# A change to a kernel

A Trainium2 kernel in raw Bass. Each change is traced through the code before it is run; then its result is given, and at the end why.

## The inputs

From the reference program:

~~~python
kernel_name = 'mk_metaformer_d4_conv_nhwc384_r4_c60a18'
~~~

The reference program's inputs, by name, type and shape:

~~~text
x: float32 [16, 16, 16, 96]
L0_conv_Wqkv: float32 [96, 288]
L0_conv_bqkv: float32 [288]
L0_conv_Wm: float32 [96, 96]
L0_conv_bm: float32 [96]
L0_conv_rel_table: float32 [49, 3]
L0_ffn_W1: float32 [384, 96]
L0_ffn_b1: float32 [384]
L0_ffn_W2: float32 [96, 384]
L0_ffn_b2: float32 [96]
L1_conv_w_qkv: float32 [96, 288]
L1_conv_w_out: float32 [96, 96]
L1_conv_b_out: float32 [96]
L1_ffn_gate_w: float32 [96, 4]
L1_ffn_gate_b: float32 [4]
L1_ffn_w1: float32 [4, 96, 384]
L1_ffn_b1: float32 [4, 384]
L1_ffn_w2: float32 [4, 384, 96]
L1_ffn_b2: float32 [4, 96]
L2_conv_w_pw1: float32 [96, 192]
L2_conv_star_scale: float32 [1]
L2_conv_star_bias: float32 [1]
L2_conv_w1: float32 [2, 8, 24, 24]
L2_conv_b1: float32 [2, 8, 24]
L2_conv_w2: float32 [2, 8, 24, 24]
L2_conv_b2: float32 [2, 8, 24]
L2_conv_w_pw2: float32 [192, 96]
L2_ffn_gate_w: float32 [96, 4]
L2_ffn_gate_b: float32 [4]
L2_ffn_w1: float32 [4, 96, 384]
L2_ffn_b1: float32 [4, 384]
L2_ffn_w2: float32 [4, 384, 96]
L2_ffn_b2: float32 [4, 96]
L3_conv_pwconv1_w: float32 [96, 192]
L3_conv_act1_scale: float32 [1]
L3_conv_act1_bias: float32 [1]
L3_conv_fc1_w: float32 [96, 24]
L3_conv_mlp_scale: float32 [1]
L3_conv_mlp_bias: float32 [1]
L3_conv_fc2_w: float32 [24, 768]
L3_conv_complex_weights: float32 [14, 8, 4, 2]
L3_conv_pwconv2_w: float32 [192, 96]
L3_ffn_gate_w: float32 [96, 4]
L3_ffn_gate_b: float32 [4]
L3_ffn_w1: float32 [4, 96, 384]
L3_ffn_b1: float32 [4, 384]
L3_ffn_w2: float32 [4, 384, 96]
L3_ffn_b2: float32 [4, 96]
~~~

## The kernel

This version passes the check below. Parts that the changes do not touch are left out, as marked.

~~~python
import numpy as np
import concourse.bass as bass
from concourse import mybir
from contextlib import ExitStack
F32 = mybir.dt.float32
F32R = mybir.dt.float32r
ALU = mybir.AluOpType
ACT = mybir.ActivationFunctionType
AX = mybir.AxisListType
P = 128
IMGS, HW, C = 16, 16, 96
TOK = IMGS * HW * HW
TILES = TOK // P
GT = 4
GROUPS = TILES // GT
GTOK = GT * P
HEADS, DH = 3, 32
QSCALE = DH ** -0.5
HID, EXP = 384, 4
# ... lines 20 to 31 left out
FG = 5
# ... lines 33 to 36 left out
def program(nc, a, out):
    ctx = ExitStack()
    with ctx:
        def sb(name, shape, dt=F32):
            return ctx.enter_context(nc.sbuf_tensor(name, shape, dt))
        def sem(name):
            return ctx.enter_context(nc.semaphore(name))
        PS = ctx.enter_context(nc.psum_tensor("PS", [P, 8, 512], F32))
        def bank(i, n=512, rows=P):
            return PS[0:rows, i, 0:n]
        TB = bank(7, 512, C)
        GP = PS[:, 4, EXP * C:EXP * C + GT * 2 * EXP]
        X = sb("X", [P, TILES * C])
        ident = sb("ident", [P, P])
# ... lines 51 to 64 left out
        onesf = sb("onesf", [P, P])
# ... lines 66 to 69 left out
        BI = sb("BI", [P, HEADS, 32])
        bm0 = sb("bm0", [P, 32])
        bm1 = sb("bm1", [P, 32])
        qT = sb("qT", [P, GTOK])
        V = sb("V", [P, GT, C])
        SC = sb("SC", [P, GT * HEADS * 64])
        mx = sb("mx", [P, HEADS * GT])
        PF = sb("PF", [P, HEADS, GT, P])
        PT = sb("PT", [P, HEADS, GTOK])
        sm = sb("sm", [P, HEADS * GT])
        rc = sb("rc", [P, HEADS * GT])
        OT = sb("OT", [C + 1, GTOK])
# ... lines 82 to 88 left out
        gsum2 = sb("gsum2", [P, 8])
        sg2 = sb("sg2", [P, CH * C])
        gmean = sb("gmean", [P, 16])
# ... lines 92 to 116 left out
        H = [sb(f"H{i}", [P, CK, GTOK]) for i in range(2)]
# ... lines 118 to 137 left out
        BL, BK, BR = 8, 24, 32
# ... lines 139 to 141 left out
        hflat = [H[i][:, :, :].rearrange("p a b -> p (a b)") for i in range(2)]
        WID = (2 * P, MED)
        R, HH = ([hflat[0][:, o:o + GT * w].rearrange("p (t m) -> p t m", t=GT) for w in WID] for o in (0, 1024))
        XP = [hflat[0][:, o:o + 1152].rearrange("p (c i r n) -> p c i r n", c=2, i=2, r=2) for o in (2048, 3200)]
        O1 = hflat[0][:, 4352:4352 + 1152].rearrange("p (q n) -> p q n", q=4)
        Z = hflat[1][:, 4608:4608 + 1152].rearrange("p (c i r n) -> p c i r n", c=2, i=2, r=2)
        CL = hflat[1][:, 0:1152].rearrange("p (c n) -> p c n", c=2)
        ZX = hflat[1][:, 1152:2304].rearrange("p (c n) -> p c n", c=2)
        XF = [hflat[0][0:C, o:o + 1024].rearrange("p (c r i f) -> p c r i f", c=2, r=2, i=2) for o in (2048, 3200)]
        HA = hflat[0][:, 4352:4352 + GT * MED].rearrange("p (t m) -> p t m", t=GT)
# ... lines 152 to 162 stand in the diff
        RB = sb("RB", [112, 3, 2 * HF])
        CW = Y2[0:NF].rearrange("p t c -> p (t c)")[:, 0:8 * HF]
        CWS = sb("CWS", [P, 8 * HF], F32R)
        fc1 = sb("fc1", [C, 24])
        fc2 = sb("fc2", [24, NF * MED])
# ... lines 168 to 182 left out
        ms_p, ms_v, ones_v, split_v = (sem(n) for n in ("ms_p", "ms_v", "ones_v", "split_v"))
        bias_pe, bias_v = sem("bias_pe"), sem("bias_v")
        wt_pe, wt_v, wm_s = sem("wt_pe"), sem("wt_v"), sem("wm_s")
        st_v, ag_p, xn_p = (sem(n) for n in ("st_v", "ag_p", "xn_p"))
        tp_pe, hi_a, lo_v, xt_used = (sem(n) for n in ("tp_pe", "hi_a", "lo_v", "xt_used"))
        xu = [sem(f"x_updated{i}") for i in range(8)]
        q_pe, k_pe, q_a, k_a, v_a, s_pe, sc_r, sc_a, mx_v, sub_v, exp_a = (
            sem(n) for n in ("q_pe", "k_pe", "q_a", "k_a", "v_a", "s_pe", "sc_r", "sc_a", "mx_v", "sub_v", "exp_a"))
        ptp_pe, pt_a, pt_v, tr_v, pv_pe, sum_v, rcp_v, nrm_v, ot_a, wo_pe = (
            sem(n) for n in ("ptp_pe", "pt_a", "pt_v", "tr_v", "pv_pe", "sum_v", "rcp_v", "nrm_v", "ot_a", "wo_pe"))
        ft_pe, fh_a, fl_v, fu_pe, y1_a, ab_v, gm1_v, gm2_v, g1_pe, g2_pe = (
            sem(n) for n in ("ft_pe", "fh_a", "fl_v", "fu_pe", "y1_a", "ab_v", "gm1_v", "gm2_v", "g1_pe", "g2_pe"))
        qs1_v, qs2_v = sem("qs1_v"), sem("qs2_v")
        fst_v, fag_p, fxn_p = (sem(n) for n in ("fst_v", "fag_p", "fxn_p"))
# ... lines 197 to 232 left out
        def has(g, n, least=0, most=GROUPS - 1):
            return not isinstance(g, int) or least <= g + n <= most
        HALF = (slice(0, P // 2), slice(P // 2, P))
        def after(eng, s, value):
            if not (isinstance(value, int) and value <= 0):
# ... lines 238 to 244 stand in the diff
        def moe_walk(eng, body):
            walk(eng, body, -1, 1, 4, GROUPS - 1)
        def mixer_walk(eng, body, first):
            walk(eng, body, first, 1, 4, GROUPS)
        def opening(g):
            return isinstance(g, int) and g == -1
        def closing(g, phase):
            return isinstance(g, int) and g == GROUPS - 1 and phase < 7
# ... lines 253 to 265 left out
        def _(sp):
            with nc.allow_non_contiguous_dma(reason="small weights"):
# ... lines 268 to 296 left out
                for _ in range(1):
# ... lines 298 to 302 left out
                        sp.dma_start(B2[x][:].rearrange("p e d -> p (e d)"),
                                     a[nx + "_b2"].rearrange("e d -> (e d)").partition_broadcast(P))\
                            .then_inc(wmoe, 16)
                        sp.dma_start(M2[x][:], a[nx + "_w2"].rearrange("e (c p) d -> p (e c) d", p=P)).then_inc(wmoe, 16)
                    sp.dma_start(tie[:], a["k_tie"]).then_inc(wfft, 16)
# ... lines 308 to 314 stand in the diff
                            sp.dma_start(PWr[l][:].rearrange("i (b k) -> i b k", b=BL)[:, :, 0:BK],
                                         a[f"{nc_}_{w}"].rearrange("i (b k) -> i b k", b=BL)).then_inc(wfft, 16)
                            for b in range(4):
                                sp.dma_start(PO[l][b * BR:b * BR + BK, :, :],
# ... lines 319 to 326 left out
                    for k in range(2):
                        for r in range(2):
                            for h in range(2):
                                rows = slice(64 * h + BR * k, 64 * h + BR * k + BK)
# ... lines 331 to 336 left out
                    for k in range(2):
                        for r in range(2):
                            for o in range(2):
                                rows, cols = (slice(64 * x + BR * k, 64 * x + BR * k + BK) for x in (r, o))
# ... lines 341 to 350 left out
                sp.wait_ge(wt_v, 7)
# ... lines 352 to 365 left out
            for g in range(GROUPS):
                sp.wait_ge(xu[7], g + 1)
                sp.dma_start(out[g * GTOK:(g + 1) * GTOK, :].rearrange("(i p) c -> p i c", p=P),
                             X[:, g * GT * C:(g + 1) * GT * C].rearrange("p (i c) -> p i c", c=C)).then_inc(stored, 16)
            sp.wait_ge(stored, 16 * GROUPS)
        @block.gpsimd
        def _(pool):
            pool.memset(half[:], -0.5).then_inc(ms_p, 1)
            pool.memset(euler[:], EULER).then_inc(ms_p, 1)
            pool.memset(quarter[:], 0.25).then_inc(ms_p, 1)
            pool.wait_ge(ms_p, 3)
            def normalise(m, eps, n, have, part, x, xn, turned, done):
                def rows(v):
# ... lines 379 to 383 left out
                pool.tensor_tensor(m2[:, 0:n], stats[:, 0:n, 2], stats[:, 0:n, 5], ALU.add).then_inc(part, 1)
# ... lines 385 to 387 left out
                pool.tensor_scalar(m2[:, 0:n], m2[:, 0:n], 1.0 / C, eps, ALU.mult, ALU.add).then_inc(part, 1)
                pool.wait_ge(part, 6 * m + 2)
                pool.tensor_tensor(ve[:, 0:n], mdif[:, 0:n], quarter[:, 0:n], ALU.mult).then_inc(part, 1)
                after(pool, turned, m)
                pool.tensor_tensor(xn, x, rows(mean), ALU.subtract).then_inc(part, 1)
                pool.wait_ge(part, 6 * m + 3)
                pool.tensor_tensor(ve[:, 0:n], ve[:, 0:n], m2[:, 0:n], ALU.add).then_inc(part, 1)
# ... lines 395 to 397 left out
                pool.tensor_tensor(xn, xn, rows(rs), ALU.mult).then_inc(done, 1)
# ... lines 399 to 406 left out
            def moe(phase, k, e):
                def body(g, p):
# ... lines 409 to 411 left out
                    if has(g, 0):
                        pool.wait_ge(gate_v, NGV * b + NGV)
                        after(pool, xu[phase], g)
                        pool.tensor_tensor(GB, G[:].unsqueeze(3).to_broadcast([P, GT, EXP, C]),
                                           B2[e][:].unsqueeze(1).to_broadcast([P, GT, EXP, C]), ALU.mult).then_inc(gb_p, 1)
                        pool.wait_ge(gb_p, n + 1)
                        pool.tensor_tensor(GB[:, :, 0:2, :], GB[:, :, 0:2, :], GB[:, :, 2:4, :], ALU.add).then_inc(gb_p, 1)
                        pool.wait_ge(gb_p, n + 2)
                        pool.tensor_tensor(GB[:, :, 0, :], GB[:, :, 0, :], GB[:, :, 1, :], ALU.add).then_inc(gb_p, 1)
# ... lines 421 to 424 left out
                    if has(g, 0):
# ... lines 426 to 428 left out
                        pool.tensor_tensor(x, x, GB[:, :, 0, :], ALU.add).then_inc(xu[phase], 1)
                moe_walk(pool, body)
            def mixer2(g, p):
                if has(g, 3, 2, PREPS[4]):
                    prep(4, 3, g + 3)
                if has(g, 0):
                    after(pool, o_v, 2 * g)
                    for c in range(2):
                        pool.wait_ge(z_a, 4 * g + 2 * c + 2)
                        pool.tensor_tensor(ZX[:, c, :], Z[:, c].rearrange("p i r n -> p (i r n)"),
                                           XP[p][:, c].rearrange("p i r n -> p (i r n)"), ALU.add).then_inc(zx_p, 1)
            def mixer3(g, p):
                def sums(order):
                    for n in order:
# ... lines 443 to 446 left out
                        for r in range(2):
                            ins = pool.tensor_tensor(o[:, :, r, :], MA[:, j, r, :].rearrange("p (e n) -> p e n", e=2),
                                                     MB[:, j, 1 - r, :].rearrange("p (e n) -> p e n", e=2), ALU.add)
# ... lines 450 to 452 left out
                if has(g, 3, 2, PREPS[6]):
                    prep(6, 5, g + 3)
                if has(g, 0):
                    sums((2, 3))
# ... lines 457 to 465 stand in the diff
            pool.memset(PWr[0][:], 0.0).then_inc(ms_p, 1)
            pool.memset(PF[:], 0.0).then_inc(ms_p, 1)
            attention(0, 0)
            for q in range(FG):
                normalise(q, EPS_T, FT, fst_v, fag_p, X[:, q * FT * C:(q + 1) * FT * C], FX, ft_pe, fxn_p)
# ... lines 471 to 480 left out
        def _(act):
            with nc.allow_non_contiguous_dma(reason="small weights"):
                act.dma_start(ident[:], a["k_ident"]).then_inc(watt, 16)
                act.dma_start(raw[0:C, 0:3 * C], a["L0_conv_Wqkv"]).then_inc(watt, 16)
                act.wait_ge(ms_v, 1)
# ... lines 486 to 495 left out
            def prep_hi(m, p, ups=None):
# ... lines 497 to 501 left out
                act.activation(XH[p][0:C, :], TB, ACT.Copy).then_inc(hi_a, 1)
# ... lines 503 to 506 left out
            def attention(phase, ka):
                bs = 32 if ka == 0 else 64
                def body(g, p):
# ... lines 510 to 512 left out
                    if has(g, 0) and ka == 1:
                        after(act, pv_pe, n)
                        for h in range(HEADS):
                            act.wait_ge(ptp_pe, 3 * g + h + 1)
                            act.activation(PT[:, h, :], bank(h), ACT.Copy).then_inc(pt_a, 1)
                    if has(g, 1):
                        act.wait_ge(sub_v, n + 2)
                        act.activation(SC[:, 0:GT * HEADS * bs], SC[:, 0:GT * HEADS * bs], ACT.Exp).then_inc(exp_a, 1)
# ... lines 521 to 539 stand in the diff
            prep_hi(0, 0)
            prep_hi(1, 1)
            attention(0, 0)
            for q in range(-1, FG):
                if 0 <= q + 1 < FG:
# ... lines 545 to 552 left out
                if 0 <= q + 1 < FG:
                    for c in range(CH):
                        act.wait_ge(cl_v, 3 * (q + 1) + c + 1)
                        after(act, fd_pe, 2 * (q + 1))
                        act.activation(YH[:, c, :], Y1[(q + 1) % 2][:, c, :], ACT.Gelu, scale=qs[:, 0:1]).then_inc(ge_a, 1)
# ... lines 558 to 560 left out
            def moe(phase, k, e):
                def gelus(b, p, lo, hi):
                    for c in GELUS[lo:hi]:
                        act.wait_ge(up_pe, CK * b + c + 1)
                        after(act, dn_pe, 4 * b - 4)
                        act.activation(H[p][:, c, :], bank(UB[c]), ACT.Gelu, bias=B1[e][:, c:c + 1]).then_inc(gelu_a, 1)
# ... lines 567 to 589 left out
            def mix_relu(kc, k, g):
# ... lines 591 to 594 left out
                for i in range(2):
                    if i == 1:
                        act.wait_ge(xt_used, 8 * k + g + 2)
                    ts = slice(2 * i, 2 * i + 2)
                    act.activation(R[kc][:, ts, :], bank(h_bank(kc, g, i), 2 * WID[kc]).rearrange("p (t m) -> p t m", t=2), ACT.Relu)\
                       .then_inc(r_a, 1)
            def mix_star(g, i):
                ts = slice(2 * i, 2 * i + 2)
                act.wait_ge(r_a, 2 * (8 + g + 1) + i + 1)
                act.activation(R[1][:, ts, :], R[1][:, ts, :], ACT.Square).then_inc(sq_a, 1)
# ... lines 605 to 608 left out
            def mix_square(g):
                for i in range(2):
                    ts = slice(2 * i, 2 * i + 2)
                    act.wait_ge(r_a, 2 * (g + 1) + i + 1)
                    act.activation(R[0][:, ts, :], R[0][:, ts, :], ACT.Square).then_inc(sq2_a, 1)
            def mix_spectrum(g, p):
                for n, j in enumerate(BY_IMAGE):
# ... lines 616 to 618 left out
                    act.activation(XP[1 - p][:, c, i, :, :], bank(dft_bank(g, j), 2 * FR).rearrange("p (r n) -> p r n", r=2), ACT.Copy,
                                   scale=SBc[0][:, 0:1]).then_inc(dc_a, 1)
# ... lines 621 to 628 left out
            def mix_out(kc, g):
# ... lines 630 to 632 left out
                act.activation(PF3, PS[:, PBK, 0:4 * C].rearrange("p (i n) -> p i n", i=2), ACT.Copy).then_inc(ps_a, 2)
            def mixer2(g, p):
# ... lines 635 to 638 left out
                if has(g, 0):
                    for j in range(4):
                        act.wait_ge(m1_pe, 4 * g + j + 1)
                        after(act, m2_pe, 4 * g)
                        act.activation(O1[:, j, :], bank(B1B[j], 2 * FR), ACT.Relu, bias=BB[0][:, j:j + 1]).then_inc(o1_a, 1)
# ... lines 644 to 655 left out
            def routing_relu(i, n=2):
                w = n // 2
                act.wait_ge(f1_pe, i + w)
                act.activation(hr[:, 0:n], TB[0:24, 0:n], ACT.Relu, scale=1.0 / (HW * HW)).then_inc(rt_a, w)
# ... lines 660 to 672 left out
            def complex_weights():
                for j in range(4):
                    act.wait_ge(cw_pe, j + 1)
                    act.activation(CW[:, 2 * j * HF:2 * (j + 1) * HF], bank(CWB[j], 2 * HF, NF), ACT.Copy,
                                   scale=-1.0 if j == 3 else 1.0).then_inc(cw_a, 1)
# ... lines 678 to 703 left out
        def _(dve):
            for i in range(3):
                dve.memset(GBr[i][:, EXP:], 0.0)
            dve.memset(raw[C:P, :], 0.0).then_inc(ms_v, 1)
            def halves(hi, lo, src, count):
                dve.tensor_copy(hi, src).then_inc(split_v, 1)
                dve.wait_ge(split_v, count + 1)
                dve.tensor_tensor(lo, src, hi.bitcast(F32), ALU.subtract).then_inc(split_v, 1)
            def prep_stats(m, n, prev, this):
                if isinstance(n, int) and n >= GROUPS:
                    dve.wait_ge(this, n - GROUPS + 1)
# ... lines 715 to 723 left out
            def prep_lo(m, p, pool=None):
                dve.wait_ge(hi_a, m + 1)
                dve.tensor_tensor(XL[p][0:C, :], TB, XH[p][0:C, :].bitcast(F32), ALU.subtract).then_inc(lo_v, 1)
                if pool is not None:
                    after(dve, f1_pe, pool - 1)
                    dve.tensor_reduce(pl[:, p, :], TB.rearrange("p (i n) -> p i n", i=2), AX.X, ALU.add).then_inc(pool_v, 1)
# ... lines 730 to 736 left out
            def ffn_lo(q):
                dve.wait_ge(fh_a, q + 1)
                dve.tensor_tensor(FL[0:C, :].rearrange("p (u n) -> p u n", u=2), PS[0:C, FT_BANKS[min(q, 1)], 0:3 * P],
                                  FH[0:C, :].bitcast(F32).rearrange("p (u n) -> p u n", u=2), ALU.subtract)\
                   .then_inc(fl_v, 1)
            def first_max(q, j):
                dve.wait_ge(y1_a, 6 * q + j + 1)
                dve.tensor_reduce(am[:, 0, j:j + 1], Y1[q % 2][:, j // 2, (j % 2) * 3 * P:(j % 2 + 1) * 3 * P],
                                  AX.X, ALU.max, apply_absolute_value=True).then_inc(ab_v, 1)
            def attention(phase, ka, prev):
                bs = 32 if ka == 0 else 64
                scv = SC[:, 0:GT * HEADS * bs].rearrange("p (u j) -> p u j", j=bs)
                sct = SC[:, 0:GT * HEADS * bs].rearrange("p (t h j) -> p t h j", t=GT, h=HEADS)
                scu = SC[:, 0:GT * HEADS * bs].rearrange("p (a v j) -> p a v j", a=2, j=bs)
                S = scores(ka).rearrange("p u t h j -> p u (t h) j")
                upd = xu[phase]
                def body(g, p):
                    n, m = 8 * ka + g, 8 * ka + g
                    if has(g, 3, 2, PREPS[phase]):
                        prep_stats(m + 3, g + 3, prev, upd)
                    if has(g, 2, 2, PREPS[phase]):
# ... lines 758 to 779 stand in the diff
                    if has(g, 1):
                        dve.wait_ge(exp_a, n + 2)
                        dve.tensor_reduce(sm[:], scv, AX.X, ALU.add).then_inc(sum_v, 1)
                        dve.wait_ge(sum_v, n + 2)
                        dve.reciprocal(rc[:], sm[:]).then_inc(rcp_v, 1)
                        dve.wait_ge(rcp_v, n + 2)
                        if ka == 1:
                            after(dve, ptp_pe, 3 * g + 3)
                            for q in range(P // bs):
                                rows = slice(q * bs, (q + 1) * bs)
                                ins = dve.tensor_tensor(PF[rows, :, :, rows].rearrange("p h t j -> p t h j"), sct[rows],
                                                        rc[rows].rearrange("p (t h) -> p t h", h=HEADS).unsqueeze(3)
                                                        .to_broadcast([bs, GT, HEADS, bs]), ALU.mult)
                            ins.then_inc(nrm_v, 1)
                        else:
                            dve.tensor_tensor(scv, scv, rc[:].unsqueeze(2).to_broadcast([P, HEADS * GT, bs]), ALU.mult)\
# ... lines 796 to 806 stand in the diff
                            dve.wait_ge(xu[0], 2)
                            ffn_stats(0)
                        if g == 6:
                            ffn_lo(0)
                            ffn_stats(1)
                            expert_weights(0)
                        if g == GROUPS - 1:
                            for j in range(6):
                                first_max(0, j)
                    if ka == 1 and isinstance(g, int) and g == GROUPS:
                        mixer_weights()
                        expert_weights(1)
                attention_walk(dve, body)
            prep_stats(0, 0, (x_first, 16), None)
# ... lines 821 to 827 stand in the diff
            for i in range(2):
                ins = dve.memset(XH[i][C:C + 1, :].bitcast(F32), 1.0)
            ins.then_inc(ones_v, 1)
            prep_stats(1, 1, (x_first, 16), None)
            dve.wait_ge(watt, 16 * 12)
            for w in range(2):
                halves(WAh[w][:], WAl[w][:], raw[:, w * 3 * C:(w + 1) * 3 * C], 2 * w)
# ... lines 835 to 841 stand in the diff
            for k in range(2):
                cols = slice(16 * k, 16 * k + 16)
                ins = dve.tensor_tensor(BI[:, :, cols], bp, bm0[:, cols].unsqueeze(1).to_broadcast([P, HEADS, 16]), ALU.mult)
            ins.then_inc(bias_v, 1)
# ... lines 846 to 851 stand in the diff
            dve.wait_ge(wt_pe, 2)
            dve.tensor_copy(w2t[:], bank(2, CH * C).rearrange("p (c o) -> p c o", c=CH)).then_inc(wt_v, 1)
            dve.wait_ge(wt_v, 2)
            dve.tensor_reduce(gsum[0:C, 0:FG], w1t[:, 0:FG * gs1].rearrange("p (g n) -> p g n", g=FG), AX.X, ALU.add)
            dve.tensor_reduce(gsum2[:, 0:FG], w2t[:, :, 0:FG * gs2].rearrange("p c (g n) -> p g c n", g=FG), AX.XY, ALU.add)\
               .then_inc(wt_v, 1)
            dve.memset(W1B[:].bitcast(F32), 0.0)
# ... lines 859 to 865 stand in the diff
                c1, c2 = slice(g * gs1, (g + 1) * gs1), slice(g * gs2, (g + 1) * gs2)
                dve.tensor_scalar(sg[0:C, c1], w1t[:, c1], gmean[0:C, g:g + 1], None, ALU.is_lt)
                ins = dve.tensor_scalar(s2[:, :, c2], w2t[:, :, c2], gmean[:, 8 + g:9 + g], None, ALU.is_lt)
            ins.then_inc(wt_v, 1)
            dve.wait_ge(wt_v, 6)
            for g in range(FG):
                c1, c2 = slice(g * gs1, (g + 1) * gs1), slice(g * gs2, (g + 1) * gs2)
                dve.scalar_tensor_tensor(W1B[0:C, c1], w1t[:, c1], gmean[0:C, g:g + 1], sg[0:C, c1], ALU.is_gt, ALU.subtract)
                ins = dve.scalar_tensor_tensor(W2B[:, :, c2], w2t[:, :, c2], gmean[:, 8 + g:9 + g], s2[:, :, c2],
                                               ALU.is_gt, ALU.subtract)
            ins.then_inc(wt_v, 1)
# ... lines 877 to 882 left out
            def zero_rows(e, buffers):
                dve.wait_ge(dn_pe, 4 * GROUPS * (e + 1))
# ... lines 885 to 887 left out
            def mixer_weights():
# ... lines 889 to 892 left out
                dve.wait_ge(wfft, 16 * NWFFT)
                for i in range(2):
                    halves(PWh[i][:], PWl[i][:], PWr[i][:], MW + 3 * i)
                    w = BW1[:, :, 1, 0:64] if i == 0 else BW[1][64:P, :, 0:64]
# ... lines 897 to 906 stand in the diff
                dve.wait_ge(qs2_v, 3 * r + 1)
                dve.reciprocal(qr[:, 1:2], qe[:, 1:2])
                dve.tensor_scalar(ql[:, 1, 0:1], qe[:, 1:2], QCLIP / QB, None, ALU.mult)
                dve.tensor_scalar(ql[:, 1, 1:2], qe[:, 1:2], -QCLIP / QB, None, ALU.mult).then_inc(qs2_v, 1)
                dve.wait_ge(qs2_v, 3 * r + 2)
                dve.tensor_scalar(qs[:, 1:2], qr[:, 1:2], QB, None, ALU.mult).then_inc(qs2_v, 1)
            for q in range(-1, FG + 1):
                r, first, output = q - 1, 0 <= q + 1 < FG, 0 <= q < FG
                for j in range(6):
                    if 0 < q + 1 < FG:
                        first_max(q + 1, j)
                    if r >= 0 and j == 2:
                        dve.wait_ge(g2_pe, 2 * r + 1)
                        dve.tensor_reduce(gmx[:, 1:2], PS[0:1, 7, 256:256 + P], AX.X, ALU.max).then_inc(gm2_v, 1)
                    if r >= 0 and j == 4:
                        second_scale(r)
                if first:
                    dve.wait_ge(ab_v, 6 * (q + 2))
                    dve.tensor_reduce(am1[:, 0:1], am[:, 0, :], AX.X, ALU.max).then_inc(gm1_v, 1)
                if r >= 0:
# ... lines 927 to 929 left out
                    dve.scalar_tensor_tensor(x6(r), Y2[:], qs[:, 1:2], x6(r), ALU.mult, ALU.add).then_inc(xu[1], 1)
                if q + 3 < FG:
                    ffn_stats(q + 3)
                if first:
                    dve.wait_ge(g1_pe, 2 * (q + 1) + 1)
                    dve.tensor_reduce(gmx[:, 0:1], PS[0:1, 7, 0:P], AX.X, ALU.max).then_inc(gm1_v, 1)
                    dve.wait_ge(g1_pe, 2 * (q + 1) + 2)
                    dve.tensor_scalar(qe[:, 0:1], PS[:, 7, P:P + 1], QEPS, None, ALU.add).then_inc(qs1_v, 1)
# ... lines 938 to 940 left out
                    dve.tensor_scalar(ql[:, 0, 1:2], qe[:, 0:1], -QCLIP / QB, None, ALU.mult).then_inc(qs1_v, 1)
                    dve.wait_ge(qs1_v, 3 * (q + 1) + 2)
                    after(dve, ge_a, 3 * (q + 1))
                    dve.tensor_scalar(qs[:, 0:1], qr[:, 0:1], QB, None, ALU.mult).then_inc(qs1_v, 1)
# ... lines 945 to 949 left out
                if output:
                    after(dve, xu[1], q)
                    for u in range(2):
                        dve.wait_ge(fd_pe, 2 * q + u + 1)
                        dve.tensor_tensor(Y2[:, 3 * u:3 * u + 3, :], bank(3 + u, 3 * C).rearrange("p (t c) -> p t c", t=3),
                                          b2bc[:].unsqueeze(1).to_broadcast([P, 3, C]), ALU.add).then_inc(y2_v, 1)
                    dve.wait_ge(y2_v, 3 * q + 2)
                    dve.tensor_reduce(am1[:, 1:2], Y2[:], AX.XY, ALU.max, apply_absolute_value=True).then_inc(gm2_v, 1)
                if FG - 2 <= q < FG:
                    dve.wait_ge(fxn_p, FG)
# ... lines 960 to 963 left out
            def gating_head(b, m, b_layer):
                dve.wait_ge(xt_used, m + 1)
                dve.tensor_tensor(gs[:], GP.rearrange("p (t e) -> p t e", t=GT),
                                  GBr[b_layer][:].unsqueeze(1).to_broadcast([P, GT, 2 * EXP]), ALU.add).then_inc(gate_v, 1)
                dve.wait_ge(gate_v, NGV * b + 1)
                sc = gs[:, :, 0:EXP]
                dve.tensor_tensor(sc, sc, gs[:, :, EXP:], ALU.add).then_inc(gate_v, 1)
                dve.wait_ge(gate_v, NGV * b + 2)
                dve.tensor_reduce(smx[:], sc, AX.X, ALU.max).then_inc(gate_v, 1)
                dve.wait_ge(gate_v, NGV * b + 3)
                dve.tensor_tensor(dl[:], sc, smx[:].unsqueeze(2).to_broadcast([P, GT, EXP]), ALU.subtract).then_inc(gate_v, 1)
            def gating_tail(b):
# ... lines 976 to 980 left out
                dve.tensor_reduce(s0[:], ex[:], AX.X, ALU.add).then_inc(gate_v, 1)
# ... lines 982 to 986 left out
                dve.tensor_tensor(cg[:], cg[:], ce[:], ALU.add).then_inc(gate_v, 1)
                dve.wait_ge(gate_v, NGV * b + 7)
                dve.tensor_reduce(rk[:], cg[:], AX.X, ALU.add).then_inc(gate_v, 1)
                dve.wait_ge(gate_v, NGV * b + 8)
                dve.scalar_tensor_tensor(me[:], rk[:], 2.0, ex[:], ALU.is_lt, ALU.mult).then_inc(gate_v, 1)
                dve.wait_ge(gate_v, NGV * b + 9)
                dve.tensor_reduce(s1[:], me[:], AX.X, ALU.add).then_inc(gate_v, 1)
                dve.wait_ge(gate_v, NGV * b + 10)
                dve.scalar_tensor_tensor(s1[:], s0[:], 1e-9, s1[:], ALU.mult, ALU.add).then_inc(gate_v, 1)
# ... lines 996 to 998 left out
                dve.tensor_tensor(G[:], me[:], s0[:].unsqueeze(2).to_broadcast([P, GT, EXP]), ALU.mult).then_inc(gate_v, 1)
# ... lines 1000 to 1094 left out
            def routing_star(i, n=2):
                w = n // 2
                dve.wait_ge(rt_a, 2 * i + 2 * w)
                dve.tensor_scalar(hh[:, 0:n], hq[:, 0:n], msb[:, 0:1], msb[:, 1:2], ALU.mult, ALU.add).then_inc(rt_v, w)
            def routing_max(i, n=2):
# ... lines 1100 to 1102 left out
                dve.tensor_reduce(lmx[:, :, 0:n], L.rearrange("p f c i -> p c i f"), AX.X, ALU.max).then_inc(rt_v, w)
# ... lines 1104 to 1106 left out
            def routing_norm(i, n=2):
                w = n // 2
                dve.wait_ge(le_a, i + w)
                dve.tensor_reduce(lsum[:, :, 0:n], le[:, :, :, 0:n].rearrange("p f c i -> p c i f"), AX.X, ALU.add).then_inc(rt_v, w)
# ... lines 1111 to 1114 left out
                dve.tensor_tensor(RTm[:, :, 0:n, :].rearrange("p c i f -> p f c i"), le[:, :, :, 0:n],
                                  lrc[:, :, 0:n].unsqueeze(1).to_broadcast([C, NF, 2, n]), ALU.mult).then_inc(rt_m, w)
            def routing_out(i, p):
                dve.wait_ge(rt_h, i + 1)
                dve.tensor_tensor(RT[p][32:32 + NF, :, :].rearrange("p q c -> p (q c)"), bank(route_bank(i), 4 * C, NF),
                                  RT[p][0:NF, :, :].rearrange("p q c -> p (q c)").bitcast(F32), ALU.subtract).then_inc(rt_x, 1)
            def complex_weights():
# ... lines 1122 to 1126 left out
                dve.tensor_tensor(CWS[64:64 + NF, :], CW[:], CWS[0:NF, :].bitcast(F32), ALU.subtract).then_inc(cw_v, 1)
# ... lines 1128 to 1130 left out
            def mixer3(g, p):
                m = 40 + g
                prep = has(g, 2, 2, PREPS[6])
                def products(order):
                    for n in order:
# ... lines 1136 to 1141 left out
                        dve.tensor_tensor(MA[:, j, :, :], XF[p][:, c, :, i, :], W[:, 0], ALU.mult).then_inc(prod_v, 1)
                        dve.tensor_tensor(MB[:, j, :, :], XF[p][:, c, :, i, :], W[:, 1], ALU.mult).then_inc(prod_v, 1)
# ... lines 1144 to 1170 left out
        def _(pe):
            def three(o, wh, wl, xh, xl):
                pe.matmul(o, wh, xh, start=True, stop=False)
                pe.matmul(o, wh, xl, start=False, stop=False)
                return pe.matmul(o, wl, xh, start=False, stop=True)
            def prep_turn(m, windows=False, extra=None):
# ... lines 1177 to 1180 left out
                for t in range(GT):
                    o = TB[:, t * P:(t + 1) * P]
                    if windows:
                        o = o.rearrange("p (h r c) -> p r h c", h=2, r=8)
                    ins = pe.transpose(o, XN[:, t, :], ident[:])
                ins.then_inc(tp_pe, 1)
# ... lines 1187 to 1193 stand in the diff
                after(pe, fl_v, q)
                for t in range(FT):
                    ins = pe.transpose(PS[0:C, FT_BANKS[min(q, 1)].start + t // 3, (t % 3) * P:(t % 3 + 1) * P], FX[:, t, :], ident[:])
                ins.then_inc(ft_pe, 1)
            def ffn_up(q, j):
                c, u = j // 2, j % 2
                if j == 0:
                    pe.wait_ge(fl_v, q + 1)
                after(pe, y1_a, 6 * q + j - 2)
                w, us = W1B[:, c * P:(c + 1) * P], slice(u * 3 * P, (u + 1) * 3 * P)
                pe.matmul(bank(j % 3, 3 * P), w, FH[:, us], start=True, stop=False)
                pe.matmul(bank(j % 3, 3 * P), w, FL[:, us], start=False, stop=True).then_inc(fu_pe, 1)
            def attention(phase, ka):
                wh, wl = WAh[ka], WAl[ka]
                bs = 32 if ka == 0 else 64
                def body(g, p):
                    n, m = 8 * ka + g, 8 * ka + g
                    more = has(g, 1)
                    if ka == 0 and isinstance(g, int) and g == GROUPS - 1:
                        pe.wait_ge(q_a, GROUPS)
                        pe.wait_ge(k_a, GROUPS)
                        ffn_turn(0)
                    if more:
                        pe.wait_ge(q_a, n + 2)
# ... lines 1218 to 1223 stand in the diff
                                ins = pe.matmul(scores(ka)[rows, t // 2, t % 2], qT[:, ts], kT[:, :, ts], start=True, stop=True)
                        ins.then_inc(s_pe, 1)
                    if has(g, 0):
                        pe.wait_ge(v_a, n + 1)
                        if ka == 1:
                            pe.wait_ge(nrm_v, n + 1)
                            pe.wait_ge(q_a, n + 2 if more else n + 1)
                            pe.wait_ge(k_a, n + 2 if more else n + 1)
                            for h in range(HEADS):
# ... lines 1233 to 1235 left out
                        else:
                            pe.wait_ge(tr_v, g + 1)
                    if has(g, -1):
                        if not has(g, 0):
                            pe.wait_ge(xu[phase], g - 1)
                        pe.wait_ge(ot_a, n)
                        for t in range(GT):
                            for rows in HALF:
                                ins = pe.matmul(PS[rows, 6, t * C:(t + 1) * C], OT[:, t * P + rows.start:t * P + rows.stop],
                                                WM[ka][:], start=True, stop=True)
                        ins.then_inc(wo_pe, 1)
# ... lines 1247 to 1279 stand in the diff
            pe.wait_ge(watt, 16 * 12)
            prep_turn(0)
            for j in range(16):
                ins = pe.matmul(PS[:, 0, j * HEADS:(j + 1) * HEADS], EH[:, j, :], rel[:], start=True, stop=True)
            ins.then_inc(bias_pe, 1)
            prep_turn(1)
            pe.wait_ge(wffn, 16 * 4)
            for c in range(CH):
                ins = pe.transpose(PS[0:C, 1, c * P:(c + 1) * P], w1raw[:, c, :], ident[:])
            ins.then_inc(wt_pe, 1)
            for c in range(CH):
                ins = pe.transpose(PS[:, 2, c * C:(c + 1) * C], w2raw[:, c * P:(c + 1) * P], ident[0:C, 0:C])
            ins.then_inc(wt_pe, 1)
            pe.wait_ge(split_v, 4)
            pe.wait_ge(bias_v, 2)
            pe.wait_ge(wt_v, 1)
            pe.wait_ge(ms_v, 3)
            pe.wait_ge(ones_v, 1)
            attention(0, 0)
            pe.wait_ge(xu[0], GROUPS)
# ... lines 1300 to 1307 left out
            def second_max(r):
                pe.wait_ge(gm2_v, 2 * r + 1)
                pe.wait_ge(qs1_v, 3 * min(r + 1, FG - 1) + 1)
                pe.transpose(PS[0:1, 7, 256:256 + P], am1[:, 1:2], ident[:]).then_inc(g2_pe, 1)
            def second_scale(r):
                pe.wait_ge(gm2_v, 2 * r + 2)
                pe.matmul(PS[:, 7, 384:385], onesf[0:1, :], gmx[:, 1:2], start=True, stop=True).then_inc(g2_pe, 1)
            for q in range(-1, FG + 1):
# ... lines 1316 to 1325 left out
                if 0 <= q + 1 < FG:
                    pe.wait_ge(gm1_v, 2 * (q + 1) + 1)
                    after(pe, qs2_v, 3 * (q - 1) + 1)
                    pe.transpose(PS[0:1, 7, 0:P], am1[:, 0:1], ident[:]).then_inc(g1_pe, 1)
# ... lines 1330 to 1333 left out
                if 0 <= q + 1 < FG:
                    pe.wait_ge(gm1_v, 2 * (q + 1) + 2)
                    pe.matmul(PS[:, 7, P:P + 1], onesf[0:1, :], gmx[:, 0:1], start=True, stop=True).then_inc(g1_pe, 1)
# ... lines 1337 to 1339 left out
            pe.wait_ge(qs2_v, 3 * (FG - 1) + 1)
# ... lines 1341 to 1343 left out
            def moe(phase, k, e, busy):
                def up(b, p, lo, hi, turned=None):
                    for c in range(lo, hi):
                        if isinstance(b, int) and b == 8 * e:
                            if c == busy:
                                pe.wait_ge(xu[phase - 1], GROUPS)
                            if c == 5:
                                pe.wait_ge(lo_v, 8 * k + 2)
                        if c == 11 and turned is not None:
                            pe.wait_ge(lo_v, turned)
                            if phase == 5 and isinstance(b, int) and b - 8 * e + 1 >= GROUPS:
                                pe.wait_ge(pool_v, b - 8 * e + 2 - GROUPS)
# ... lines 1356 to 1360 left out
                    for c in range(lo, hi):
                        rows, cs = slice(c % 3 * 32, c % 3 * 32 + 32), slice(c * P, (c + 1) * P)
                        pe.matmul(bank(UB[c]), M1h[e][rows, cs], XL[p][rows, :], start=False, stop=True).then_inc(up_pe, 1)
                def gate(b, p):
                    after(pe, gate_v, NGV * b - NGV + 1)
                    for t in range(GT):
                        ts, o = slice(t * P, (t + 1) * P), 2 * t * EXP
# ... lines 1368 to 1370 left out
                def down(b, g, p, t):
                    Y = bank(4 + t % 2, EXP * C)
                    if t == 0:
                        if isinstance(g, int) and g == 0:
                            pe.wait_ge(xu[phase - 1], GROUPS)
# ... lines 1376 to 1430 left out
            def mix_h(kc, k, g, p):
                m = 8 * k + g
                pe.wait_ge(lo_v, m + 2)
                for t in range(GT):
                    ts = slice(t * P, (t + 1) * P)
# ... lines 1436 to 1478 left out
            def first_mlp(g, p):
                for c in range(2):
                    for r in range(2):
                        for h in range(2):
                            rows = slice(64 * h, 64 * h + 64)
# ... lines 1484 to 1552 left out
            def mixer3(g, p):
                def weights(order):
# ... lines 1555 to 1656 left out
    both = np.stack([inv2, inv2 * np.array([1, -1])[:, None, None]], 0)
# ... lines 1658 to 1671 left out
~~~

## The check

Each version is built for the chip and then run in the instruction-level simulator with its race detector on. The run must end, and the outputs must be finite and agree with the reference within bounds. A version can fail by a data race, a semaphore race, a deadlock, NaN or inf, wrong values, a read of memory that it has not written, or a refusal by the build. The simulator fills memory that was never written with NaN and refuses most reads of bytes that still belong to an earlier tile.

## Change 1, to the kernel above

~~~diff
--- before.py
+++ after.py
@@ -152,11 +152,12 @@
         OF = [hflat[1][:, o:o + 1024].rearrange("p (c i n) -> p c i n", c=2, i=2) for o in (2304, 3840)]
         PF3 = hflat[1][:, 3456:3456 + 384].rearrange("p (i n) -> p i n", i=2)
         OU = hflat[1][:, 2304:2304 + 1152].rearrange("p (c i r n) -> p c i r n", c=2, i=2, r=2)
-        PA = [hflat[1][:, o:o + HEADS * GTOK].rearrange("p (h t) -> p h t", h=HEADS) for o in (3072, 4608)]
+        PA = [hflat[1][:, o:o + GT * HEADS * 32] for o in (3072, 3456)]
         kT = hflat[0][:, 4608:4608 + HEADS * GTOK].rearrange("p (h t) -> p h t", h=HEADS)
         Y1 = [hflat[1][:, o:o + CH * FT * P].rearrange("p (c n) -> p c n", c=CH) for o in (0, CH * FT * P)]
         FX = hflat[0][:, CH * FT * P:CH * FT * P + FT * C].rearrange("p (t c) -> p t c", t=FT)
         FT_BANKS = (slice(0, 2), slice(5, 7))
+        KB, VB = (4, 1), (6, 2)
         YH = hflat[0][:, 0:CH * FT * P].rearrange("p (c n) -> p c n", c=CH)
         EH = hflat[0][0:49, 0:16 * P].rearrange("p (j n) -> p j n", j=16)
         cwx = sb("cwx", [112, 2 * NF])
@@ -238,7 +239,7 @@
                 eng.wait_ge(s, value)
         def scores(ka):
             if ka == 0:
-                return PS[:, 3:4, 0:GT * HEADS * 32].rearrange("p b (u t h j) -> p (b u) t h j", u=2, t=2, h=HEADS)
+                return PS[:, 5:6, 0:GT * HEADS * 32].rearrange("p b (u t h j) -> p (b u) t h j", u=2, t=2, h=HEADS)
             return PS[:, 3:5, 0:2 * HEADS * 64].rearrange("p u (t h j) -> p u t h j", t=2, h=HEADS)
         def attention_walk(eng, body):
             walk(eng, body, -2, 1, 4, GROUPS)
@@ -308,7 +309,7 @@
                     sp.dma_start(FDFT[:], a["k_dft"]).then_inc(wfft, 16)
                     sp.dma_start(GDFT[:], a["k_idft"]).then_inc(wfft, 16)
                     sp.dma_start(RB[:], a["k_bicubic"]).then_inc(wfft, 16)
-                    sp.wait_ge(ms_p, 5)
+                    sp.wait_ge(ms_p, 4)
                     for l, (w, nc_) in enumerate((("w_pw1", "L2_conv"), ("pwconv1_w", "L3_conv"))):
                         w2 = a["L2_conv_w_pw2" if l == 0 else "L3_conv_pwconv2_w"]
                         if l == 0:
@@ -457,9 +458,6 @@
             prep(0, 0, 0)
             prep(0, 0, 1)
             for i in range(2):
-                ins = pool.memset(PA[i], 0.0)
-            ins.then_inc(ms_p, 1)
-            for i in range(2):
                 pool.memset(BW[i][:], 0.0)
                 pool.memset(BB[i][:], 0.0)
             pool.memset(PO[0][:], 0.0)
@@ -521,19 +519,27 @@
                     if has(g, 0):
                         act.wait_ge(pv_pe, n + 1)
                         after(act, wo_pe, n)
-                        act.activation(OT[0:C, :], bank(5, 512, C), ACT.Copy).then_inc(ot_a, 1)
+                        if ka == 1:
+                            act.activation(OT[0:C, :], bank(5, 512, C), ACT.Copy).then_inc(ot_a, 1)
+                        else:
+                            act.activation(OT[0:C, :].rearrange("c (t q j) -> c q t j", t=GT, q=4),
+                                           PS[0:C, 0:4, 0:GTOK // 4].rearrange("c q (t j) -> c q t j", t=GT), ACT.Copy).then_inc(ot_a, 1)
                     if has(g, 2):
-                        act.wait_ge(q_pe, n + 3)
                         after(act, s_pe, n + 2)
-                        act.activation(qT[0:C, :], bank(0, 512, C), ACT.Copy, scale=QSCALE).then_inc(q_a, 1)
+                        if ka == 1:
+                            act.wait_ge(q_pe, n + 3)
+                            act.activation(qT[0:C, :], bank(0, 512, C), ACT.Copy, scale=QSCALE).then_inc(q_a, 1)
                         act.wait_ge(k_pe, n + 3)
                         for h in range(HEADS):
                             rows = slice(h * DH, (h + 1) * DH)
-                            ins = act.activation(kT[rows, h, :], PS[rows, 1, :], ACT.Copy)
+                            ins = act.activation(kT[rows, h, :], PS[rows, KB[ka], :], ACT.Copy)
                         ins.then_inc(k_a, 1)
+                        if ka == 0:
+                            act.wait_ge(q_pe, n + 3)
+                            act.activation(qT[0:C, :], bank(0, 512, C), ACT.Copy, scale=QSCALE).then_inc(q_a, 1)
                     if has(g, 1):
                         act.wait_ge(xt_used, m + 2)
-                        act.activation(V[:].rearrange("p t c -> p (t c)"), bank(2, GT * C), ACT.Copy).then_inc(v_a, 1)
+                        act.activation(V[:].rearrange("p t c -> p (t c)"), bank(VB[ka], GT * C), ACT.Copy).then_inc(v_a, 1)
                     if has(g, 3, 2, PREPS[phase]):
                         prep_hi(m + 3, 1 - p)
                 attention_walk(act, body)
@@ -758,22 +764,14 @@
                         prep_lo(m + 2, p)
                     if has(g, 1):
                         dve.wait_ge(s_pe, n + 2)
+                        dve.tensor_reduce(mx[:].rearrange("p (u v) -> p u v", u=2), S, AX.X, ALU.max).then_inc(mx_v, 1)
+                        dve.wait_ge(mx_v, n + 2)
                         if ka == 0:
                             after(dve, tr_v, g + 1)
-                            dve.tensor_tensor(sct, scores(0).rearrange("p u t h j -> p (u t) h j"),
-                                              BI[:].unsqueeze(1).to_broadcast([P, GT, HEADS, bs]), ALU.add).then_inc(sc_r, 1)
-                            dve.wait_ge(sc_r, n + 2)
-                            dve.tensor_reduce(mx[:], scv, AX.X, ALU.max).then_inc(mx_v, 1)
-                        else:
-                            dve.tensor_reduce(mx[:].rearrange("p (u v) -> p u v", u=2), S, AX.X, ALU.max).then_inc(mx_v, 1)
-                        dve.wait_ge(mx_v, n + 2)
-                        if ka == 0:
-                            dve.tensor_tensor(scv, scv, mx[:].unsqueeze(2).to_broadcast([P, HEADS * GT, bs]), ALU.subtract)\
-                               .then_inc(sub_v, 1)
                         else:
                             after(dve, nrm_v, n + 1)
-                            dve.tensor_tensor(scu, S, mx[:].rearrange("p (u v) -> p u v", u=2).unsqueeze(3)
-                                              .to_broadcast([P, 2, GT * HEADS // 2, bs]), ALU.subtract).then_inc(sub_v, 1)
+                        dve.tensor_tensor(scu, S, mx[:].rearrange("p (u v) -> p u v", u=2).unsqueeze(3)
+                                          .to_broadcast([P, 2, GT * HEADS // 2, bs]), ALU.subtract).then_inc(sub_v, 1)
                     if has(g, -1):
                         dve.wait_ge(wo_pe, n)
                         dve.tensor_tensor(xg(g - 1), xg(g - 1), bank(6, GT * C), ALU.add).then_inc(upd, 1)
@@ -796,11 +794,7 @@
                                .then_inc(nrm_v, 1)
                             dve.wait_ge(nrm_v, n + 2)
                             after(dve, pv_pe, g)
-                            for q in range(P // bs):
-                                rows = slice(q * bs, (q + 1) * bs)
-                                ins = dve.transpose(PA[1 - p][rows, :, :].rearrange("p h (t j) -> p t h j", t=GT)[:, :, :, rows],
-                                                    sct[rows])
-                            ins.then_inc(tr_v, 1)
+                            dve.transpose(PA[1 - p], SC[:, 0:GT * HEADS * bs]).then_inc(tr_v, 1)
                     if ka == 0 and isinstance(g, int):
                         if g == 5:
                             dve.wait_ge(xn_p, 8)
@@ -821,7 +815,6 @@
             for i in range(2):
                 dve.memset(XH[i][C:P, :].bitcast(F32), 0.0)
                 dve.memset(XL[i][C:P, :].bitcast(F32), 0.0)
-            dve.memset(qT[C:P, :], 0.0)
             dve.memset(OT[C:C + 1, :], 1.0)
             dve.memset(onesf[:], 1.0).then_inc(ms_v, 1)
             dve.wait_ge(ms_v, 2)
@@ -835,7 +828,7 @@
             prep_lo(0, 0)
             dve.memset(FH[C:P].bitcast(F32), 0.0)
             dve.memset(FL[C:P].bitcast(F32), 0.0)
-            dve.memset(kT, 0.0).then_inc(ms_v, 1)
+            dve.memset(kT[0:C], 0.0).then_inc(ms_v, 1)
             prep_lo(1, 1)
             dve.wait_ge(bias_pe, 1)
             bp = bank(0, 16 * HEADS).rearrange("p (j h) -> p h j", h=HEADS)
@@ -846,6 +839,9 @@
             dve.wait_ge(bias_v, 1)
             dve.tensor_tensor(BI[:], BI[:], bm1[:].unsqueeze(1).to_broadcast([P, HEADS, 32]), ALU.add).then_inc(bias_v, 1)
             dve.wait_ge(bias_v, 2)
+            dve.tensor_copy(qT[C:P, :].rearrange("p (r j) -> p r j", j=32), ident[C:P, C:P].unsqueeze(1).to_broadcast([P - C, GTOK // 32, 32]))
+            dve.tensor_copy(kT[C:P].rearrange("p h (r j) -> p h r j", j=32),
+                            BI[C:P].unsqueeze(2).to_broadcast([P - C, HEADS, GTOK // 32, 32])).then_inc(bias_v, 1)
             gs1, gs2 = HID // FG, C // FG
             dve.wait_ge(wt_pe, 1)
             dve.tensor_copy(w1t[:], bank(1, HID, C)).then_inc(wt_v, 1)
@@ -859,7 +855,7 @@
             dve.memset(W2B[:], 0.0).then_inc(wt_v, 1)
             dve.wait_ge(wt_pe, 3)
             dve.tensor_scalar(gmean[:, 0:FG], bank(3, FG), 1.0 / (gs1 * C), None, ALU.mult)
-            dve.tensor_scalar(gmean[:, 8:8 + FG], bank(4, FG), 1.0 / (gs2 * HID), None, ALU.mult).then_inc(wt_v, 1)
+            dve.tensor_scalar(gmean[:, 8:8 + FG], PS[:, 3, 16:16 + FG], 1.0 / (gs2 * HID), None, ALU.mult).then_inc(wt_v, 1)
             dve.wait_ge(wt_v, 5)
             s2 = sg2[:].rearrange("p (c o) -> p c o", c=CH)
             for g in range(FG):
@@ -897,10 +893,11 @@
                     if i == 0:
                         dve.tensor_scalar(SBc[0][:, 2:3], SBc[0][:, 1:2], float(HW), None, ALU.mult)
                     dve.tensor_scalar(w, w, -1.0, None, ALU.mult).then_inc(split_v, 1)
-            dve.wait_ge(ms_p, 4)
             attention(0, 0, (xin, 16 * 3))
             dve.wait_ge(xu[0], GROUPS)
-            dve.wait_ge(ms_p, 6)
+            dve.wait_ge(s_pe, GROUPS)
+            dve.memset(qT[C:P, :], 0.0).then_inc(ms_v, 1)
+            dve.wait_ge(ms_p, 5)
             def second_scale(r):
                 dve.wait_ge(g2_pe, 2 * r + 2)
                 dve.tensor_scalar(qe[:, 1:2], PS[:, 7, 384:385], QEPS, None, ALU.add).then_inc(qs2_v, 1)
@@ -1187,7 +1184,7 @@
             def weight_sums():
                 pe.wait_ge(wt_v, 3)
                 pe.matmul(PS[:, 3, 0:FG], onesf[0:C, :], gsum[0:C, 0:FG], start=True, stop=True)
-                pe.matmul(PS[:, 4, 0:FG], onesf[:], gsum2[:, 0:FG], start=True, stop=True).then_inc(wt_pe, 1)
+                pe.matmul(PS[:, 3, 16:16 + FG], onesf[:], gsum2[:, 0:FG], start=True, stop=True).then_inc(wt_pe, 1)
                 pe.wait_ge(wt_v, 5)
             def ffn_turn(q):
                 pe.wait_ge(fxn_p, q + 1)
@@ -1218,6 +1215,11 @@
                         pe.wait_ge(k_a, n + 2)
                         if has(g, 0):
                             pe.wait_ge(sub_v, n + 1)
+                        if isinstance(g, int) and g == -1:
+                            if ka == 0:
+                                pe.wait_ge(bias_v, 3)
+                            else:
+                                pe.wait_ge(ms_v, 4)
                         for t in range(GT):
                             for w in range(P // bs):
                                 rows, ts = slice(w * bs, (w + 1) * bs), slice(t * P + w * bs, t * P + (w + 1) * bs)
@@ -1247,33 +1249,49 @@
                     if has(g, 0):
                         if ka == 1:
                             pe.wait_ge(pt_a, 3 * g + 3)
-                        weights = PT if ka == 1 else PA[p]
-                        after(pe, ot_a, n)
+                        elif isinstance(g, int) and g == GROUPS - 1:
+                            pe.wait_ge(fl_v, 1)
+                        if not has(g, -1):
+                            after(pe, ot_a, n)
                         for t in range(GT):
-                            for h in range(HEADS):
-                                rows = slice(h * DH, (h + 1) * DH)
-                                o = PS[rows, 5, t * P:(t + 1) * P]
-                                if ka == 1:
-                                    o = o.rearrange("p (r h c) -> p h r c", h=2, r=8)
-                                ins = pe.matmul(o, V[:, t, rows], weights[:, h, t * P:(t + 1) * P], start=True, stop=True)
+                            if ka == 1:
+                                for h in range(HEADS):
+                                    rows = slice(h * DH, (h + 1) * DH)
+                                    o = PS[rows, 5, t * P:(t + 1) * P].rearrange("p (r h c) -> p h r c", h=2, r=8)
+                                    ins = pe.matmul(o, V[:, t, rows], PT[:, h, t * P:(t + 1) * P], start=True, stop=True)
+                            else:
+                                for q in range(P // bs):
+                                    keys = slice(q * bs, (q + 1) * bs)
+                                    for h in range(HEADS):
+                                        rows = slice(h * DH, (h + 1) * DH)
+                                        ins = pe.matmul(PS[rows, q, t * bs:(t + 1) * bs], V[keys, t, rows],
+                                                        PA[p][keys, (t * HEADS + h) * bs:(t * HEADS + h + 1) * bs], start=True, stop=True)
                         ins.then_inc(pv_pe, 1)
                     if has(g, 2):
                         xh, xl = XH[p], XL[p]
                         pe.wait_ge(lo_v, m + 3)
-                        three(bank(0, 512, C), wh[:, 0:C], wl[:, 0:C], xh[:], xl[:]).then_inc(q_pe, 1)
-                        three(bank(1, 512, C), wh[:, C:2 * C], wl[:, C:2 * C], xh[:], xl[:]).then_inc(k_pe, 1)
+                        if ka == 1:
+                            three(bank(0, 512, C), wh[:, 0:C], wl[:, 0:C], xh[:], xl[:]).then_inc(q_pe, 1)
+                        three(bank(KB[ka], 512, C), wh[:, C:2 * C], wl[:, C:2 * C], xh[:], xl[:]).then_inc(k_pe, 1)
+                        if ka == 0:
+                            if has(g, 0):
+                                pe.wait_ge(ot_a, n + 1)
+                            three(bank(0, 512, C), wh[:, 0:C], wl[:, 0:C], xh[:], xl[:]).then_inc(q_pe, 1)
                     if ka == 0 and isinstance(g, int) and g == -2:
                         weight_sums()
                     if more:
                         xh, xl = XH[1 - p], XL[1 - p]
+                        if ka == 0 and has(g, -1):
+                            pe.wait_ge(xu[0], g)
                         for t in range(GT):
                             ts = slice(t * P, (t + 1) * P)
-                            ins = three(PS[:, 2, t * C:(t + 1) * C], xh[:, ts], xl[:, ts], wh[:, 2 * C:], wl[:, 2 * C:])
+                            ins = three(PS[:, VB[ka], t * C:(t + 1) * C], xh[:, ts], xl[:, ts], wh[:, 2 * C:], wl[:, 2 * C:])
                         ins.then_inc(xt_used, 1)
                     if has(g, 3, 2, PREPS[phase]):
                         prep_turn(m + 3, ka == 1 and has(g, 3))
                     if ka == 0 and isinstance(g, int) and g == GROUPS - 1:
                         pe.wait_ge(wt_v, 7)
+                        pe.wait_ge(ot_a, GROUPS)
                         for j in range(6):
                             ffn_up(0, j)
                 attention_walk(pe, body)
~~~

### Trace

1. Hunks in order.
 - PA becomes two [128, 384] slices of H[1] at 3072 and 3456. New tables KB=(4,1), VB=(6,2).
 - scores(0) moves from bank 3 to bank 5.
 - sp waits ms_p 4 instead of 5; the Pool memset of PA, with its increment, goes.
 - ACT: for ka 0, OT is read from banks 0..3, columns 0:128. K comes from bank KB, before Q. V comes from bank VB.
 - DVE: the bias add goes; max and subtract read PSUM for both ka. One transpose fills PA.
 - The qT memset moves after attention(0,0) as ms_v 4. kT's memset covers 0:C. New copies put ident into qT[C:P] and BI into kT[C:P], as bias_v 3.
 - gmean's second sum moves to bank 3, column 16. The dve ms_p waits change to 5.
 - PE: scores at g=-1 wait bias_v 3 or ms_v 4. PV becomes K=32 pieces into banks 0..3. K is issued before Q, with an ot_a wait. V waits xu[0]. There are waits on fl_v 1 and ot_a GROUPS at g=7.

2. Counts. GROUPS = 32/4 = 8. attention_walk gives g = -2..8. On ms_p, half, euler and quarter give 3; the removed PA memset gave one; the waits of 5 and 6 drop by one (5 to 4, 6 to 5), and the dve wait of 4 for PA itself goes. Consistent. On ms_v: raw 1, onesf 2, kT 3, new qT memset 4. Consistent with the two PE waits.

3. Does the bias folded into the matmul give the same number? qT[96+r, i] = ident[96+r, 96+(i mod 32)], and kT[96+r, h, j] = BI[96+r, h, j mod 32]. The product adds BI[96+(i mod 32), h, j]. The old add used BI[i, h, j]. They agree if BI repeats every 32 partitions; the table's construction is partly left out, though its 32-wide window form fits. QSCALE touches qT[0:C] only. ident is loaded before `dve.wait_ge(watt, 16 * 12)`. BI is waited by bias_v 2 before the copy. PE's bias_v 3 covers both copies, as the second copy carries the increment on the same queue. For ka 1, rows 96.. of qT are zeroed after s_pe 8, and PE waits ms_v 4. Closed as far as printed.

4. Transpose: a [128, 384] source in 32x32 blocks gives PA[32q+j, (t*3+h)*32+i] = SC[32q+i, (t,h,j)]. PV reads `PA[p][keys, (t * HEADS + h) * bs:...]` with keys 32q..32q+31, against V[keys, t, rows]. Indices match. The unwritten off-diagonal parts of the old PA are no longer read, so the memset is not missed. Output column t*32+j in bank q; OT's view (t q j) puts it at t*128+q*32+j. Correct. Slots: writing PA[1-p] waits pv_pe g, so PV(g-1) is done.

5. Row tiles: q=0..3 start at partitions 0, 32, 64, 96. The Trainium skill allows those tile positions, and says different row tiles must not write one bank at the same time. Here each row tile q has its own bank q, and heads take quadrants 0..2. No collision among PV pieces.

6. Bank 6 shared by Wo and V. Body g: Wo(g-1) after v_a g+1, which says V(g) has been read. V(g+1) follows `pe.wait_ge(xu[0], g)`, which says Wo(g-1) has been added. For g=0, v_a 1 suffices. For g=7 there is no V. DVE's xu depends on wo_pe, issued earlier in the same PE body, so no cycle. Bank 6 closes.

7. Bank 4 (K): k_a n+2 is waited at body start, before K(g+2). Bank 5 (scores): sub_v n+1 is waited before the next scores. Bank 3: weight sums are read before wt_v 5, waited in body -2. Closed.

8. Bank 0 in the steady state. Body 3: q_a 5 says Q(4) has been copied; ot_a 3 says OT(2) has been read; PV(3) then writes banks 0..3. Before Q(5), `pe.wait_ge(ot_a, n + 1)` = 4 says OT(3) has been read. ACT reaches OT(3) after exp(4), which depends on scores(4) from the start of that body, so no deadlock. That wait sits inside `if has(g, 2)`, so bodies 6 and 7 skip it.

9. What does PE write to banks 0..3 after PV(6) in body 6? V(7) goes to bank 6, after xu[0] >= 6. Then body 7 opens with `pe.wait_ge(q_a, GROUPS)`, `pe.wait_ge(k_a, GROUPS)`, `ffn_turn(0)`. FT_BANKS[0] is slice(0, 2), so the six transposes write PS[0:96, 0..1, 0:384]. ACT's OT(6) reads PS[0:96, 0:4, 0:128] after pv_pe 7 and signals ot_a 7. Is ot_a 7 waited before ffn_turn(0)? PE's wait `pe.wait_ge(ot_a, n)` with n=7 stands under has(g, -1), later in body 7.

10. Could another wait imply it? q_a 8 and k_a 8 come from ACT body 5, ahead of OT(6) in ACT body 6. xu[0] 6 is the add of Wo(5), which needs only ot_a 6. ffn_turn itself has `pe.wait_ge(fxn_p, q + 1)` = 1 and an after on fl_v 0, which is empty. fxn_p 1 comes from Pool, fed by ffn_stats(0) in DVE body 5, behind xu[0] 2 and xn_p 8. None follows OT(6). A prep_turn in body 6 would be for n=9; PREPS is left out, and the printed wait xn_p 8 at g=5 suggests preps end at 7; that prep's own waits would concern TB in any case. So OT(6) and the FFN transposes are unordered on the same bytes of banks 0 and 1.

11. Was this pair safe before? PV then lived in bank 5, and banks 0 and 1 held only Q and K, which the q_a and k_a waits release. The change puts PV(6) in those banks without a matching wait. The later `pe.wait_ge(fl_v, 1)` protects FT from PV(7), and `pe.wait_ge(ot_a, GROUPS)` protects PV(7) from ffn_up; neither covers OT(6) against FT.

12. Remaining: PV(7) waits fl_v 1, which needs DVE body 6's ffn_lo(0), itself needing fh_a 1 after ft_pe. ACT's placement of that copy is left out, so the cycle question stays open on it; nothing printed shows one. ffn_up(0) writes banks 0..2 after ot_a 8. Fine.

13. Forecast: the first fault supported by printed lines is the unordered pair, PE's ffn_turn(0) transposes into banks 0 and 1 against ACT's read for OT(6). It is also a same-bank, same-quadrant access by two engines, which the Trainium skill says the hardware does not arbitrate. The race detector should report it even where timing would keep the values right.

Verdict before the run: it fails with a data race (chance of passing: 10 in 100).

### Result

The version failed with a data race.

~~~text
PsumBankConflict: PSUM bank conflict (core 0): PE WRITE(PS) and the earlier Activation READ(PS) both use PSUM bank 0, partitions 0-31, and nothing orders them: the earlier instruction is Activation instruction #74 and engine PE is only synchronized with Activation instructions through #72.
Prior Instruction I-2284 : ACT Activation wait:S[wo_pe]>=6 out=[dt.float32@OT_set:[[512, 96], [32, 4], [128, 4], [1, 32]]] in=[dt.float32@PS_set:[[4096, 96], [512, 4], [1, 128]], 0, 1, 0] func=ActivationFunctionType.Copy  update:S[ot_a]++1
Current Instruction I-8533 :  PE Matmult wait:S[fxn_p]>=1 out=[dt.float32@PS_set:[[4096, 96], [1, 128]]] in=[dt.float32@ident_set:[[128, 128], [1, 128]], dt.float32@H0_set+2304:[[6144, 128], [1, 96]]] start_tensor_calc=True stop_tensor_calc=True is_transpose=True tile_size=(128, 128) tile_position=(0, 0) 
~~~

## Trying a fix

Steps 9 to 11 found this fault. I-2284, waiting `wo_pe` >= 6, is the copy OT(6), Activation #74; I-8533, waiting `fxn_p` >= 1, is an `ffn_turn(0)` transpose into bank 0. PE is synchronized only through Activation #72, so `ot_a` 7 must be waited first.

~~~diff
--- before.py
+++ after.py
@@ -1210,4 +1210,5 @@
                         pe.wait_ge(q_a, GROUPS)
                         pe.wait_ge(k_a, GROUPS)
+                        pe.wait_ge(ot_a, GROUPS - 1)
                         ffn_turn(0)
                     if more:
~~~

The increment to `ot_a` 7 comes with OT(6), so the transposes then follow its read of banks 0 to 3. OT(6) needs `pv_pe` 7 and `wo_pe` 6, both issued in PE body 6, and the message shows it running before the transpose, so no cycle appears. The risk is a second fault behind this one: the `fl_v` 1 wait before PV(7) rests on the left-out place of the FH copy, and the folded bias on left-out tables. Chance of passing: 82 in 100.

The patched version passed the check.

The run confirms that `ot_a` 7, waited before `ffn_turn(0)`, closes the reported pair, and that neither the `fl_v` 1 wait nor the folded bias, both resting on left-out lines, stops the check; the patched version was not run on a chip. The patch cures the fault. It gives up only the overlap of those transposes with the OT(6) copy, and keeps every part of the change.

## Why change 1 failed

The deciding rule, in the message and the Trainium skill's PSUM page, is that two engines touching one bank and quadrant must be ordered. In the passing kernel PV wrote bank 5, so the `q_a` and `k_a` waits were enough for banks 0 and 1. The skill page measures such overlaps as a hardware error with wrong read data, and the transposes would also overwrite PV(6); so a chip is exposed whenever a transpose meets the copy's read in time or comes before it (not run).

The trace in hindsight. The forecast was right, for the reported cause; steps 9 and 10 decided it.

Step 1, "The dve ms_p waits change to 5": one wait, of 4, is deleted, and the other goes from 6 to 5, as step 2 says correctly. Step 11, "banks 0 and 1 held only Q and K": true of attention's own products with `ka` 0, but bank 0 also held the bias products, bank 1 the `w1raw` transposes, and both the FFN work (`ffn_turn(0)` and `ffn_up(0, j)` inside that same walk) and, with `ka` 1, what `act.activation(PT[:, h, :], bank(h), ACT.Copy)` reads.

Step 3 rested on BI's left-out table, step 10 partly on PREPS, step 12 on ACT's left-out FFN copy. The message settles step 10, since it finds the pair unordered; the patched version's simulator pass settles the other two for that run: values agree within the bounds and nothing deadlocks.

To carry over. When a producer's output moves to other PSUM banks, list every other access to those banks, the code before, after and at the end of the loop included.
